# A change to a kernel

A Trainium2 kernel in raw Bass for eight cores. Each change is traced through the code before it is run; then its result is given, and at the end why.

## The inputs

From the reference program:

~~~python
kernel_name = 'mk_adaln_d2_jaxref_r8_e6a54d'
~~~

The reference program's inputs, by name, type and shape, before any split over the cores:

~~~text
L0_attn_x: float32 [8, 512, 128]
L0_attn_W_qkv: float32 [128, 384]
L0_attn_b_qkv: float32 [384]
L0_attn_W_out: float32 [128, 128]
L0_attn_b_out: float32 [128]
L0_ffn_gate_w: float32 [8, 128]
L0_ffn_rms_w: float32 [128]
L0_ffn_W1: float32 [8, 352, 128]
L0_ffn_W2: float32 [8, 352, 128]
L0_ffn_W3: float32 [8, 128, 352]
L0_c: float32 [8, 128]
L0_wmod: float32 [128, 768]
L1_attn_Wq: float32 [128, 128]
L1_attn_bq: float32 [128]
L1_attn_Wk: float32 [128, 128]
L1_attn_bk: float32 [128]
L1_attn_Wv: float32 [128, 1024]
L1_attn_bv: float32 [1024]
L1_attn_gamma: float32 [128]
L1_attn_beta: float32 [128]
L1_ffn_w_gate: float32 [352, 128]
L1_ffn_w_up: float32 [352, 128]
L1_ffn_w_down: float32 [128, 352]
L1_c: float32 [8, 128]
L1_wmod: float32 [128, 768]
~~~

## The kernel

This version passes the check below. Parts that the changes do not touch are left out, as marked.

~~~python
import math
from contextlib import ExitStack
import concourse.bass as bass
from concourse import mybir
F32 = mybir.dt.float32
F32R = mybir.dt.float32r
BF16 = mybir.dt.bfloat16
U32 = mybir.dt.uint32
ALU = mybir.AluOpType
ACT = mybir.ActivationFunctionType
AX = mybir.AxisListType
CORES = 8
P = 128
S, D = 512, 128
TB = S // P
E, DE = 8, 352
EH = E // 2
CH = [128, 128, 96]
# ... lines 19 to 36 stand in the diff
        self.keep = {"MC": 13 * BANK, "HT": 38 * BANK, "M": 4 * BANK, "KB": 2 * BANK, "K": 2 * BANK, "Q": BANK,
                     "S": [0] * self.tiles if causal else [2 * BANK, 0, 0, 0]}
        self.score_rows = [[(3, 0)], [(2, 0)], [(1, 0), (0, 256)]] if causal else [[(q, 0)] for q in reversed(range(TB))]
        self.score_tiles = [(n, i) for n in range(len(self.score_rows)) for i in range(self.per)]
        self.units = [[(0, 0)], [(1, 0)], [(2, 0), (3, 256)]] if causal else [[(k, 0)] for k in range(TB)]
        starts = [sum(self.width(v) for v in range(u)) for u in range(len(self.units))]
        self.starts, self.columns = starts, starts[-1] + self.width(len(self.units) - 1)
# ... lines 44 to 51 stand in the diff
        k, c = self.units[u][-1]
        return c + S - self.first_query(k)
    def tasks(self, early, between):
        order, behind, credit = list(early), [], 0.0
        given, cost = 1.2, {"T": 1.0, "PV": 0.5 if self.causal else 0.8, "OT": 1.0}
        def follow():
            nonlocal credit
            credit += given
            while behind and credit >= cost[behind[0][0]]:
                credit -= cost[behind[0][0]]
                order.append(behind.pop(0))
            credit = min(credit, given)
        last = len(self.score_tiles) - 1
        for s in range(self.tiles):
            for n, tile in enumerate(self.score_tiles):
                order.append(("S", s, *tile))
                if n == 1 and s:
                    order.append(("M", s - 1))
                follow()
                if n == 2 and s:
# ... lines 72 to 83 stand in the diff
        while rest:
            order += new[:2] + rest[:1]
            new, rest = new[2:], rest[1:]
        return order + new
    def second(self, s):
        heads = range(s * self.per, (s + 1) * self.per)
        g, full = heads[-1] // 4, heads[-1] % 4 == 3
        order = []
# ... lines 92 to 101 left out
class Slots:
    def __init__(self, banks, ready, read, kinds, layers):
        self.banks, self.count, self.ready, self.read, self.kinds = banks, len(read), ready, read, kinds
        tasks = [(layer, task) for layer, tasks in layers for task in tasks if task[0] in kinds]
        assert len(set(tasks)) == len(tasks)
        self.number = {task: n for n, task in enumerate(tasks)}
class Slot:
# ... lines 109 to 111 left out
        self.bank, self.read = self.slots.banks[:, which, :], self.slots.read[which]
    def wait_free(self, pe):
        wait(pe, self.read, self.n // self.slots.count)
    def made(self, instruction):
        instruction.then_inc(self.slots.ready, 1)
    def wait_ready(self, engine):
        engine.wait_ge(self.slots.ready, self.n + 1)
    def wait_read(self, engine):
        engine.wait_ge(self.read, self.n // self.slots.count + 1)
def columns(half):
# ... lines 122 to 125 left out
def wait_all(engine, waits):
    for semaphore, value in waits:
        engine.wait_ge(semaphore, value)
class Steps:
    def __init__(self, engine, semaphore):
        self.engine, self.semaphore, self.n = engine, semaphore, 0
# ... lines 132 to 137 left out
        self.nc, self.zeros, self.ready = nc, zeros, ready
    def keep(self, pe, bank, columns):
        pe.wait_ge(self.ready, 1)
        for first in range(0, columns, BANK):
            n = min(BANK, columns - first)
            self.nc.tensor.matmul(bank[:, 0:n], self.zeros[:, 0:P], self.zeros[:, 0:n], start=True, stop=True)
def spread(row, blocks=TB):
# ... lines 145 to 147 left out
        last = nc.vector.bn_stats(stats[:, t, :], source(t))
    steps.then(last)
    for t in blocks:
        last = nc.vector.bn_aggr(mv[:, t, :], stats[:, t, :])
# ... lines 152 to 154 left out
        last = nc.vector.tensor_scalar(out[:, t, :], source[:, t, :], mv[:, t, 0:1], rstd[:, t:t + 1],
                                       ALU.subtract, ALU.mult)
    return last
class Rstd:
# ... lines 159 to 162 left out
    def ask(self, variance, eps):
        self.asked += 1
        self.nc.vector.tensor_scalar(variance, variance, eps, None, ALU.add).then_inc(self.var_ready, 1)
# ... lines 166 to 177 left out
        last = nc.vector.scalar_tensor_tensor(out[:, t, :], source[:, t, :], mv[:, t, 0:1], mods[:, 1, :],
                                              ALU.subtract, ALU.mult)
# ... lines 180 to 182 left out
        last = nc.vector.scalar_tensor_tensor(out[:, t, :], out[:, t, :], rstd[:, t:t + 1], mods[:, 0, :],
                                              ALU.mult, ALU.add)
# ... lines 185 to 189 left out
class Quantizer:
    STEPS, SIZE = 8, 4
# ... lines 192 to 230 left out
class AttentionPhase:
    def __init__(self, nc, sb, sem, att, shared, w):
        self.nc, self.att, self.shared, self.w = nc, att, shared, w
        name = att.name
        self.stats = sb(f"{name}_stats", [P, TB, 6])
        self.mv = sb(f"{name}_mv", [P, TB, 2])
        self.rstd = sb(f"{name}_rstd", [P, TB])
        self.vaug = sb(f"{name}_vaug", [P, TB, att.heads, SPARE])
# ... lines 239 to 245 stand in the diff
    def transposed(self, h, u):
        att = self.att
        s, i = divmod(h, att.per)
        return (s * len(att.units) + u) * att.per + i
    def transposed_bank(self, n):
        banks, last = self.shared["banks"], self.transposed(self.att.heads - self.att.per, 0)
        if n < last + T_BANKS:
# ... lines 253 to 261 stand in the diff
        ident = sh["ident"]
        qs, hT, pt, pv = sh["qs"], sh["hT"], sh["pt"], sh["pv"]
        dk = att.dk
        if kind in self.KINDS:
            slot = self.slot(kind, *k)
            bank = slot.bank
            if kind == "HT":
                if k[0] == 0 and not att.causal:
                    sh["clock"].keep(pe, pv, att.keep["HT"])
                pe.wait_ge(sem["hn_ready"], k[0] + 1)
# ... lines 272 to 287 left out
            if kind == "M":
# ... lines 289 to 291 left out
                pe.wait_ge(sem["max_ready"], k[0] + 1)
            if kind == "OT":
                pe.wait_ge(sem["ot_ready"], sum(k) + 1)
            if kind == "P1":
                for g in range(att.groups):
                    self.slot("OT", g, *(k if len(att.halves(g)) > 1 else ())).wait_read(pe)
# ... lines 298 to 304 left out
        if kind in ("QB", "KB"):
            part = columns(k[0])
            last = nc.tensor.matmul(bank[:, part], w["wqk"][:, int(kind == "KB"), :], hT[:, part],
# ... lines 308 to 320 stand in the diff
                                        start=True, stop=True)
# ... lines 322 to 332 stand in the diff
                                        sh["identr"][:, :], start=True, stop=True)
        if kind == "T":
            h, u = k
            n = self.transposed(h, u)
            s = h // att.per
            if h % att.per == 0 and u == 0:
# ... lines 339 to 355 stand in the diff
            if kb == 0:
                self.slot("V", 0).wait_read(pe)
                wait_all(pe, w["vaug_ready"])
                wait(pe, sem["ot_ready"], g)
            u, c = att.place[kb]
            if att.causal:
                pe.wait_ge(sem["masked"], TB * g + kb + 1)
            else:
                pe.wait_ge(sem["p_ready"], self.transposed(4 * g + 3, u) + 1)
            first = att.first_query(kb)
# ... lines 366 to 390 left out
        if kind in self.KINDS:
            slot.made(last)
    def scalar(self, act, kind, *k):
        nc, att, sh, w, sem = self.nc, self.att, self.shared, self.w, self.sem
        if kind == "HT":
# ... lines 396 to 398 left out
            scale, bias = w["affine"]
            part = columns(k[0])
            nc.scalar.activation(sh["hT"][:, part], slot.bank[:, part], ACT.Identity, bias=bias, scale=scale)\
                .then_inc(slot.read, 1)
        if kind in ("QB", "KB"):
            side = int(kind == "KB")
# ... lines 405 to 407 left out
            bias = w["bqk"][:, side:side + 1]
            part = columns(k[0])
            nc.scalar.activation(sh["parts"][:, side, 0, part], slot.bank[:, part], ACT.Identity, bias=bias)\
                .then_inc(sem["high_ready"], 1)
        if kind == "Q":
            slot = self.slot(kind, *k)
# ... lines 414 to 425 stand in the diff
            g = h // 4
            act.wait_ge(sem["t_ready"], n + 1)
            if h % 4 == 0 and u == 0:
                wait(act, sem["pv_ready"], g - 1)
            width, start = att.width(u), att.starts[u]
            nc.scalar.activation(sh["pt"][:, g % 2, h % 4, start:start + width], self.transposed_bank(n)[0][:, 0:width],
                                 ACT.Exp)\
                .then_inc(sem["p_ready"], 1)
        if kind == "PV" and k[1] == TB - 1:
            g = k[0]
            act.wait_ge(sem["pv_ready"], g + 1)
            if g:
                self.slot("OT", g - 1).wait_ready(act)
            for half in att.halves(g):
                part = slice(att.blocks(*half)[0] * P, (att.blocks(*half)[-1] + 1) * P)
                nc.scalar.activation(sh["ot"][:, part], sh["pv"][:, part], ACT.Copy).then_inc(sem["ot_ready"], 1)
        if kind == "P1":
            slot = self.slot(kind, *k)
            slot.wait_ready(act)
            part = slice(att.blocks(*k)[0] * P, (att.blocks(*k)[-1] + 1) * P)
# ... lines 446 to 454 stand in the diff
        if kind in ("QB", "KB"):
            side = int(kind == "KB")
            dve.wait_ge(sem["high_ready"], len(HALVES) * (1 - side) + k[0] + 1)
            part = columns(k[0])
# ... lines 459 to 467 stand in the diff
                last = nc.vector.tensor_tensor(
                    self.vaug[:, t, :, 0:dk], bank[:, t * D:(t + 1) * D].rearrange("p (h d) -> p h d", d=dk),
                    w["bv"][:, :].rearrange("p (h d) -> p h d", d=dk), ALU.add)
            last.then_inc(slot.read, 1)
        if kind == "S":
# ... lines 473 to 480 stand in the diff
                                                          sh["mask"][:, S - keys:S], 1.0, LOWEST, ALU.add, ALU.max, top)
                else:
                    last = nc.vector.tensor_reduce(top, bank[:, c:c + keys], AX.X, ALU.max)
            last.then_inc(slot.read, 1)
        if kind == "MP":
# ... lines 486 to 492 stand in the diff
            dve.wait_ge(sem["max_chain"], s + 1)
            nc.vector.tensor_tensor(parts[:, :, :, 1], self.max[:, s, :, :], parts[:, :, :, 0].bitcast(F32),
                                    ALU.subtract).then_inc(sem["max_ready"], 1)
        if kind == "M":
            s = k[0]
            nc.vector.tensor_tensor(qs[:, s, :], qs[:, s, :].bitcast(F32), bank, ALU.add).then_inc(slot.read, 1)
        if kind == "OT":
            g = k[0]
            if att.causal:
                blocks = att.blocks(*k[1:])
                part = slice(blocks[0], blocks[-1] + 1)
# ... lines 504 to 510 left out
            if g:
                self.slot("OT", g - 1).wait_read(dve)
            nc.vector.reciprocal(r, o[:, :, :, dk]).then_inc(sem["rec_ready"], 1)
            dve.wait_ge(sem["rec_ready"], sum(k) + 1)
            nc.vector.tensor_tensor(dst.rearrange("p q (h d) -> p q h d", d=dk), o[:, :, :, 0:dk],
                                    r.unsqueeze(3).broadcast_to(list(r.shape) + [dk]), ALU.mult)\
                .then_inc(slot.read, 1)
        if kind == "P2":
            wait_all(dve, w["x_biased"])
            part = slice(att.blocks(*k)[0], att.blocks(*k)[-1] + 1)
            nc.vector.tensor_tensor(sh["X"][:, part, :], sh["X"][:, part, :],
                                    bank.rearrange("p (t d) -> p t d", t=TB)[:, part], ALU.add).then_inc(slot.read, 1)
    def gpsimd(self, pool, kind, *k):
        if kind == "T" and self.att.causal and k[0] % 4 == 3:
            att, (h, u) = self.att, k
            g = h // 4
            pool.wait_ge(self.sem["p_ready"], self.transposed(h, u) + 1)
            for kb, c in att.units[u]:
                start = att.starts[u] + c
                p = self.shared["pt"][:, g % 2, :, start:start + P]
                self.nc.gpsimd.affine_select(p, p, [[0, 4], [1, P]], ALU.is_ge, 0.0, base=0, channel_multiplier=-1)\
                    .then_inc(self.sem["masked"], 1)
class MoePhase:
    def __init__(self, nc, sb, sem, shared, w):
        self.nc, self.shared, self.w = nc, shared, w
        banks = shared["banks"]
# ... lines 537 to 549 left out
        self.hot = sb("moe_hot", [P, TB, 2, E])
# ... lines 551 to 553 left out
        self.sem = {n: sem(f"moe_{n}") for n in (
            "chain", "h_ready", "yn_ready", "yT_ready", "y_high_ready", "y_low_ready", "turned", "routed",
            "gap_ready", "half_ready", "gh_chain", "x_gh_ready", "ug_ready", "silu_ready", "hid_ready",
            "down_ready", "down_read")}
    def down_bank(self, e, t):
        return self.misc if e == E - 1 and t < TB // 2 else self.down
    def tensor(self, pe, fp4):
        nc, w, sem, ident = self.nc, self.w, self.sem, self.shared["ident"]
# ... lines 562 to 615 left out
        nc, w, sem = self.nc, self.w, self.sem
# ... lines 617 to 638 left out
        nc, w, sem, X = self.nc, self.w, self.sem, self.shared["X"]
# ... lines 640 to 716 left out
    def gpsimd(self, pool):
        nc, sem, X, mods = self.nc, self.sem, self.shared["X"], self.w["mods"]
        self.w["rstd"].gpsimd(pool, self.rstd[:, 0, :], self.mv[:, 0, :, 1])
        for half in HALVES:
            part = slice(half[0], half[-1] + 1)
# ... lines 722 to 730 left out
        self.nc, self.shared, self.w, self.bank = nc, shared, w, bank
        self.quantize = Quantizer(nc, lambda n, *a: sb("w4_" + n, *a), sem("w4_quantized"), 3 * D)
        self.turned, self.read = sem("w4_turned"), sem("w4_read")
# ... lines 734 to 737 left out
        for step in range(Quantizer.STEPS):
# ... lines 739 to 754 left out
        w, bank = self.w[self.NAMES[n]], self.bank
# ... lines 756 to 762 left out
class Fp4Phase:
    HB = 2
    def __init__(self, nc, sb, sem, shared, w, attention):
        self.nc, self.shared, self.w, self.attention = nc, shared, w, attention
        HB = self.HB
# ... lines 768 to 778 left out
        self.sem = {n: sem(f"f_{n}") for n in (
            "chain", "stored")}
    def slot(self, *task):
        return Slot(self.shared["slots"], "c", *task)
    def half(self, h):
        return range(self.HB * h, self.HB * (h + 1))
    def tensor(self, pe, kind, k, n=0):
        nc, w, sem, ident = self.nc, self.w, self.sem, self.shared["ident"]
        if kind not in ("XT", "GU", "GV", "TR", "DN"):
            return
        slot = self.slot(kind, k)
        bank = slot.bank
# ... lines 791 to 824 left out
    def scalar(self, act, kind, k, n=0):
        nc, sem = self.nc, self.sem
# ... lines 827 to 830 left out
        if kind not in ("XT", "GU", "TR"):
# ... lines 832 to 834 left out
        slot = self.slot(kind, k)
# ... lines 836 to 852 left out
    def norm(self, dve, k, n):
        nc, w, X, blocks = self.nc, self.w, self.shared["X"], self.half(k)
        part = slice(blocks[0], blocks[-1] + 1)
        attn, mods = self.shared["attn"][:, part, :], w["mods"]
        done = self.sem["chain"]
        if n == 0:
            self.attention.slot("OT", k).wait_read(dve)
# ... lines 860 to 880 left out
    def vector(self, dve, kind, k, n=0):
        nc, w, sem, X = self.nc, self.w, self.sem, self.shared["X"]
# ... lines 883 to 893 left out
        if kind == "GV":
# ... lines 895 to 897 left out
            nc.vector.tensor_tensor(self.hid[:, k, :], self.silu[:, k, :], slot.bank[:, 0:DE], ALU.mult)\
                .then_inc(slot.read, 1)
        if kind == "TR" and k == TB - 1:
# ... lines 901 to 905 left out
            nc.vector.tensor_copy(self.hidT[0:CH[2], k % 2, 2, :], src[0:CH[2], 2, :]).then_inc(slot.read, 1)
        if kind == "X":
            slot = self.slot("DN", k)
            part = slice(self.HB * k, self.HB * (k + 1))
            slot.wait_ready(dve)
            nc.vector.tensor_tensor(X[:, part, :], X[:, part, :],
                                    slot.bank[:, 0:self.HB * D].rearrange("p (t d) -> p t d", d=D), ALU.add)\
                .then_inc(slot.read, 1)
    def gpsimd(self, pool, kind, k, n=0):
        if kind == "F1" and n == 3:
            part = slice(self.HB * k, self.HB * (k + 1))
            self.w["rstd"].gpsimd(pool, self.rstd[:, part], self.mv[:, part, 1])
    def sync(self, sp, out):
        for k in range(TB // self.HB):
            self.slot("DN", k).wait_read(sp)
            part = slice(self.HB * k, self.HB * (k + 1))
            sp.dma_start(out.rearrange("(t p) d -> p t d", p=P)[:, part, :], self.shared["X"][:, part, :])\
                .then_inc(self.sem["stored"], 16)
        sp.wait_ge(self.sem["stored"], 16 * (TB // self.HB))
# ... lines 925 to 939 stand in the diff
    sized = Fp4Phase.NORM + Quantizer.SIZE
    c_tasks[at:at] = norm[0][:sized]
    at = len(c_tasks) - 1 - c_tasks[::-1].index(("T", L1.heads - 1, len(L1.units) - 1))
    c_tasks[at:at] = norm[0][sized:]
    at = c_tasks.index(("OT", 1))
    c_tasks[at:at] = [("XT", 0)]
    c_tasks += [("GU", 0), *norm[1][0:2], ("GV", 0), norm[1][2], ("GU", 1), norm[1][3], ("GV", 1)]
    first = [hidden[t][n] for n in range(Quantizer.STEPS) for t in range(2)]
    for step in norm[1][4:]:
# ... lines 949 to 954 left out
    with ExitStack() as ctx:
        def sb(n, shape, dt=F32):
            return ctx.enter_context(nc.sbuf_tensor(n, shape, dt))
        def sem(n):
            return ctx.enter_context(nc.semaphore(n))
        banks = ctx.enter_context(nc.psum_tensor("banks", [P, 8, BANK], F32))[:, :, :]
        layers = [("a", a_tasks), ("c", c_tasks)]
        slots = [Slots(banks[:, 0:S_BANKS, :], sem("scores_ready"), [sem(f"scores{n}_read") for n in range(S_BANKS)],
                       ("KB", "S", "GU", "GV", "TR"), layers),
                 Slots(banks[:, 6:8, :], sem("misc_ready"), [sem(f"misc{n}_read") for n in range(2)],
                       ("MC", "MOD", "HT", "QB", "Q", "K", "V", "M", "OT", "P1", "P2", "XT", "DN"), layers)]
        X = sb("X", [P, TB, D])
# ... lines 967 to 976 stand in the diff
        zeros_bf16 = sb("zeros_bf16", [P, BANK], BF16)
        clock = sh["clock"] = Clock(nc, zeros_bf16, sem("zeros_bf16_ready"))
        modcol = sb("modcol", [P, 2])
# ... lines 980 to 982 left out
        loaded = {n: sem(f"{n}_loaded") for n in
# ... lines 984 to 994 left out
                    "places": sb(f"{n}_places", [P, 2, 2, P], F32R), "q_rows": sb(f"{n}_q_rows", [P, 4]),
                    "wv": sb(f"{n}_wv", [P, D]), "bv": sb(f"{n}_bv", [P, D])}
        a, c = layer_weights("a"), layer_weights("c")
        a["wo"], a["bo"] = sb("a_wo", [P, D]), sb("a_bo", [P, D])
        c["gamma"], c["beta"] = sb("c_gamma", [P, 1]), sb("c_beta", [P, 1])
# ... lines 1000 to 1007 stand in the diff
        with ExitStack() as until_moe:
            def msb(n, shape, dt=F32):
                return until_moe.enter_context(nc.sbuf_tensor(n, shape, dt))
            m = {"raw": msb("w12_raw", [P, 2, EH * DE]), "high": msb("w12_high", [P, 2, E * DE], F32R),
                 "low": msb("w12_low", [P, 2, E * DE], F32R), "w3": msb("w3", [P, 3, E, D])}
            with ExitStack() as first:
                def fsb(n, shape, dt=F32):
                    return first.enter_context(nc.sbuf_tensor(n, shape, dt))
                a_pt = fsb("a_pt", [P, 2, 4, L0.columns])
                A = AttentionPhase(nc, fsb, sem, L0, dict(sh, pt=a_pt), a)
# ... lines 1018 to 1024 stand in the diff
                moe = MoePhase(nc, ssb, sem, sh, m)
                f["wg_raw"], f["wu_raw"], f["wd_raw"] = (
                    ssb("wg_raw", [P, 3 * D]), ssb("wu_raw", [P, 3 * D]), ssb("wd_raw", [P, DE]))
                wv_wide, bv_wide = ssb("wv_wide", [P, 8 * D]), ssb("bv_wide", [P, 8 * D])
                c_places_raw = ssb("c_places_raw", [P, 2, 2, P])
                fp4_weights = Fp4Weights(nc, ssb, sem, sh, f, moe.misc)
        C.shared["pt"] = sb("c_pt", [P, 2, 4, L1.columns])
        fp4 = Fp4Phase(nc, sb, sem, sh, f, C)
# ... lines 1033 to 1046 stand in the diff
                 affine=(c["gamma"][:, 0:1], c["beta"][:, 0:1]), affine_ready=[(loaded["c_second"], 16 * C_SECOND)])
        m.update(small, mods=mods[:, 1], small_loaded=loaded["small"], SMALL=SMALL, low_ready=ready["low"],
                 w3_scaled=ready["w3"])
        f.update(raw_loaded=loaded["raw"], fp4_ready=fp4_weights.read, wd_scaled=ready["wd"], mods=mods[:, 3],
                 )
        column = lambda v: v.rearrange("(p a) -> p a", a=1)
        row = lambda v: v.rearrange("(a n) -> a n", a=1).broadcast_to([P, v.shape[0]])
# ... lines 1054 to 1062 left out
        block = ctx.enter_context(nc.Block())
        @block.sync
        def _(sp):
            sp.dma_start(X[:, :, :], i["x"].rearrange("(t p) d -> p t d", p=P)).then_inc(loaded["x"], 16)
            for dst, src in ((sh["ident"][:, :], i["ident"]), (a["wqk"][:, :, :], i["a_wqk"]),
# ... lines 1068 to 1074 stand in the diff
                             (a["wo"][:, :], i["W_out"]), (a["bo"][:, :], row(i["b_out"]))):
                sp.dma_start(dst, src).then_inc(loaded["second"], 16)
            for n, src in enumerate(("W1T", "W2T")):
                sp.dma_start(m["raw"][:, n, :], i[src][:, 0:EH * DE]).then_inc(loaded["w12_first"], 16)
            for k in range(3):
                sp.dma_start(m["w3"][0:CH[k], k, :, :], i["W3T"][k * P:k * P + CH[k]]).then_inc(loaded["w3"], 16)
            for dst, src in ((small["router"][:, :], i["routerT"]), (small["rms"][:, :], column(i["rms_w"])),
# ... lines 1082 to 1088 stand in the diff
                    sp.wait_ge(ready["low"], EH)
                    for n, src in enumerate(("W1T", "W2T")):
                        sp.dma_start(m["raw"][:, n, :], i[src][:, EH * DE:]).then_inc(loaded["w12_second"], 16)
            x_updated.wait_read(sp)
            sp.wait_ge(ready["raw_zeros"], 2)
            for n, src in (("wg_raw", i["w_gate"]), ("wu_raw", i["w_up"])):
                for k in range(3):
                    sp.dma_start(f[n][0:CH[k], k * D:(k + 1) * D], src[k * P:k * P + CH[k], :])\
                        .then_inc(loaded["raw"], 16)
            sp.dma_start(f["wd_raw"][:, :], i["w_down"]).then_inc(loaded["raw"], 16)
            for dst, src in ((wv_wide[:, :], i["Wv"]), (bv_wide[:, :], row(i["bv"])),
                             (c_places_raw[:, :, :, :], i["c_places"]), (c["beta"][:, :], column(i["beta"])),
                             (c["gamma"][:, :], column(i["gamma"]))):
                sp.dma_start(dst, src).then_inc(loaded["c_second"], 16)
            fp4.sync(sp, out)
        @block.gpsimd
        def _(pool):
            def zeros(n, phase):
                dk = phase.att.dk
                nc.gpsimd.memset(phase.maxparts[:, :, :, :].bitcast(F32), 0.0).then_inc(ready[f"{n}_zeros"], 1)
                nc.gpsimd.memset(phase.vaug[:, :, :, dk + 1:SPARE], 0.0).then_inc(ready[f"{n}_zeros"], 1)
                nc.gpsimd.memset(phase.vaug[:, :, :, dk], 1.0).then_inc(ready[f"{n}_zeros"], 1)
# ... lines 1111 to 1118 left out
            nc.gpsimd.memset(sh["mask"][:, 0:S - P], 0.0).then_inc(ready["mask_zeros"], 1)
            zeros("a", A)
            rstd.gpsimd(pool, A.rstd[:, :], A.mv[:, :, 1])
            for kind, *k in a_tasks:
                if kind == "GATES":
                    for n in range(4):
                        Slot(slots, "a", "MOD", n).wait_read(pool)
                    rows = mods[0:1, :, :, :]
                    scales, gates = rows[:, :, 1, :], rows[:, :, 2, :]
                    steps = Steps(pool, mod_chain)
                    nc.gpsimd.tensor_scalar(scales, scales, 1.0, None, ALU.add).then_inc(ready["modrows"], 1)
# ... lines 1130 to 1138 left out
                    pool.dma_start(mods[:, :, :, :].rearrange("p n k d -> p (n k d)"), row(modrows_dram))\
                        .then_inc(loaded["mods"], 16)
                if kind == "WO":
                    pool.wait_ge(loaded["mods"], 16)
                    pool.wait_ge(loaded["second"], 16 * SECOND)
# ... lines 1144 to 1147 left out
                    pool.wait_ge(A.sem["hn_ready"], len(HALVES))
# ... lines 1149 to 1154 left out
                elif kind == "W3":
                    pool.wait_ge(loaded["w3"], 48)
# ... lines 1157 to 1170 left out
            nc.gpsimd.tensor_copy(c["places"][:, :, :, :], c_places_raw[:, :, :, :]).then_inc(ready["c_places"], 1)
            ones = sh["ident"][:, :].rearrange("p (t a c) -> p a t c", t=2, a=2)
# ... lines 1173 to 1186 left out
            for half in HALVES:
                part = slice(half[0], half[-1] + 1)
# ... lines 1189 to 1193 left out
        def _(dve):
# ... lines 1195 to 1212 left out
                    nc.vector.tensor_copy(a["places"][:, :, :, :], places_raw).then_inc(ready["a_places"], 1)
# ... lines 1214 to 1230 left out
            for half, n in zip(HALVES, asked):
                rstd.wait(dve, n)
                normalize(nc, hn, hn, C.mv, C.rstd, half).then_inc(C.sem["hn_ready"], 1)
# ... lines 1234 to 1238 left out
        def _(act):
            def high(act, e):
                act.wait_ge(loaded["w12_second" if e >= EH else "w12_first"], 32)
# ... lines 1242 to 1244 left out
            for dst, src in ((cT[:, 0, :], i["c0T"]), (cT[:, 1, :], i["c1T"])):
                act.dma_start(dst, src).then_inc(loaded["c"], 16)
            for n in range(2):
                act.dma_start(wmod[:, n, :], i[f"wmod{n}"]).then_inc(loaded[f"wmod{n}"], 16)
            act.wait_ge(loaded["c"], 32)
# ... lines 1250 to 1252 left out
            for kind, *k in a_tasks:
                if kind == "HT":
                    Slot(slots, "a", "MC", 0).wait_read(act)
                if kind == "HIGH":
                    high(act, *k)
                elif kind == "MOD":
                    slot = Slot(slots, "a", kind, *k)
                    slot.wait_ready(act)
                    nc.scalar.activation(mods[0:1, k[0], :, :].rearrange("p k d -> p (k d)"), slot.bank[0:1, 0:3 * D],
                                         ACT.Copy).then_inc(slot.read, 1)
# ... lines 1263 to 1272 left out
        def _(pe):
            for kind, *k in a_tasks:
                if kind in ("MC", "MOD"):
                    slot = Slot(slots, "a", kind, *k)
                    slot.wait_free(pe)
                    if kind == "MC":
                        clock.keep(pe, sh["pv"], L0.keep["MC"])
                        pe.wait_ge(ready["silu"], 1)
                        pe.wait_ge(loaded["wmod0"], 16)
# ... lines 1282 to 1284 left out
                    else:
                        n, half = divmod(k[0], 2)
                        if n:
                            pe.wait_ge(loaded["wmod1"], 16)
# ... lines 1289 to 1291 left out
                else:
                    if kind == "V":
                        pe.wait_ge(loaded["second"], 16 * SECOND)
# ... lines 1295 to 1298 left out
def kernel(**inputs):
    import ml_dtypes
    import numpy as np
    import concourse.bacc as bacc
# ... lines 1303 to 1308 stand in the diff
            for n, part in enumerate(parts):
# ... lines 1310 to 1316 stand in the diff
            for h in range(att.heads):
                slope = np.float32(2.0 ** (-0.5 * (h + 1)))
# ... lines 1319 to 1340 stand in the diff
    later = np.triu(np.full((P, P), -1e30, np.float32), 1)
# ... lines 1342 to 1354 stand in the diff
        "iota": lay(np.broadcast_to(np.arange(E, dtype=np.float32), (P, E))),
        "mask": later,
    }
    cores = [dict(arrays, x=lay(x["L0_attn_x"][n]), c0T=lay(x["L0_c"][n:n + 1].T), c1T=lay(x["L1_c"][n:n + 1].T))
# ... lines 1359 to 1367 left out
~~~

## The check

Each version is built for the chip and then run in the instruction-level simulator with its race detector on. The run must end, and the outputs must be finite and agree with the reference within bounds. A version can fail by a data race, a semaphore race, a deadlock, NaN or inf, wrong values, a read of memory that it has not written, or a refusal by the build. The simulator fills memory that was never written with NaN and refuses most reads of bytes that still belong to an earlier tile. The race detector takes semaphore waits and drains, with what follows from them, as order. Queue order serves between TensorE's matmuls and transposes, except in the row-tile case below; on another engine it does not order a compute instruction's write after an earlier compute instruction's read, whatever the distance. It also counts as data races, when nothing orders them, two engines on one PSUM bank and 32-partition quadrant, reads included; two matmuls from different row tiles of one tiling mode into one bank and quadrant; and two Pool instructions in which different Q7 cores both read or both write the same 16 partitions, the cores being counted from each operand's start partition. A wait on an engine's compute instruction covers its earlier compute instructions. Most reads of SBUF or PSUM bytes last written under another tensor's name are refused, padding included.

## Change 1, to the kernel above

~~~diff
--- before.py
+++ after.py
@@ -19,18 +19,21 @@
 FP4 = 16
 SPARE = 32
 BANDS = 3
+SUMS = 4
+HEAD_KEYS = 12
 HALVES = (range(0, TB // 2), range(TB // 2, TB))
 BANK = 512
 S_BANKS, T_BANKS = 3, 2
 RING = S_BANKS + T_BANKS
-SUMS = 2 * S_BANKS
 class Attention:
     def __init__(self, name, heads, causal):
         self.name, self.heads, self.causal = name, heads, causal
         self.dk = D // heads
         self.rows = 2 + 3 * self.dk + (2 if causal else 0)
-        self.block = 32 if self.rows <= 32 else 64
-        self.per = P // self.block
+        self.block = 28 if causal else 64
+        self.per = 4 if causal else 2
+        assert self.rows <= self.block
+        self.used = self.per * self.block
         self.tiles = heads // self.per
         self.groups = heads // 4
         self.scale = 1.0 / math.sqrt(self.dk)
@@ -44,8 +47,6 @@
         self.place = {k: (u, starts[u] + c) for u, unit in enumerate(self.units) for k, c in unit}
     def keys(self, q):
         return P * (q + 1) if self.causal else S
-    def masked_score(self, s, i, q):
-        return s * TB * self.per + (self.per * (TB - 1 - q) + i if q > 1 else 2 * self.per + 2 * i + 1 - q)
     def first_query(self, k):
         return P * k if self.causal else 0
     def width(self, u):
@@ -72,12 +73,14 @@
                     behind = self.merge(behind, self.second(s - 1))
                 if n == 2 and s and s + 1 < self.tiles:
                     order.append(("Q", s + 1))
-                if n == last and s + 2 < self.tiles:
-                    order.append(("K", s + 2))
+                if s and s + 1 < self.tiles:
+                    order += self.keys_made(s + 1, n - last // 2)
                 order += between.get((s, n), [])
             order.append(("MP", s))
         order.append(("M", self.tiles - 1))
         return order + self.merge(behind, self.second(self.tiles - 1))
+    def keys_made(self, s, step):
+        return [("K", s)] * (step == 0) + [("KE", s, step)] * (step in range(self.per))
     def merge(self, behind, new):
         n = max([0] + [n + 1 for n, x in enumerate(behind) if x[0] == "T"])
         order, rest = behind[:n], behind[n:]
@@ -239,7 +242,7 @@
         self.maxparts = shared["maxparts"]
         self.max = sb(f"{name}_negmax", [P, att.tiles, TB, att.per])
         self.sem = {n: sem(f"{name}_{n}") for n in (
-            "masked", "hn_ready", "high_ready", "max_chain", "max_ready", "t_ready", "p_ready",
+            "masked", "keys_ready", "hn_ready", "high_ready", "max_chain", "max_ready", "t_ready", "p_ready",
             "pv_ready", "ot_ready", "rec_ready")}
     def slot(self, *task):
         return Slot(self.shared["slots"], self.att.name, *task)
@@ -253,9 +256,8 @@
             return banks[:, S_BANKS + n % T_BANKS, :], n + 1 - T_BANKS
         j = (n - last) % RING
         return banks[:, S_BANKS + (last + j) % T_BANKS if j < T_BANKS else j - T_BANKS, :], n + 1 - RING
-    def head_rows(self, h):
-        first = h % self.att.per * self.att.block
-        return slice(first, first + self.att.rows)
+    def head_keys(self, h):
+        return self.shared["head_keys"][:, h % HEAD_KEYS, :]
     KINDS = ("HT", "QB", "KB", "Q", "K", "V", "S", "M", "OT", "P1", "P2")
     def tensor(self, pe, kind, *k):
         nc, att, sh, w, sem = self.nc, self.att, self.shared, self.w, self.sem
@@ -308,13 +310,13 @@
                                     start=True, stop=True)
         if kind in ("Q", "K"):
             side, rows = int(kind == "K"), slice(32 * k[0], 32 * (k[0] + 1))
-            bands = att.causal and kind == "Q"
+            consts = att.causal
             for part in range(2):
                 last = nc.tensor.matmul(bank, w["places"][rows, side, part, :], sh["parts"][rows, side, part, :],
-                                        start=part == 0, stop=part == 1 and not bands)
-            if bands:
-                rows = slice(rows.start, rows.start + BANDS)
-                last = nc.tensor.matmul(bank, sh["bands"][rows, 0:P], sh["bands"][rows, P:P + S], start=False, stop=True)
+                                        start=part == 0, stop=part == 1 and not consts)
+            if consts:
+                last = nc.tensor.matmul(bank, sh["consts"][:, side, 0:P], sh["consts"][:, side, P:P + S],
+                                        start=False, stop=True)
         if kind == "V":
             for t in range(TB):
                 last = nc.tensor.matmul(bank[:, t * D:(t + 1) * D], hT[:, t * P:(t + 1) * P], w["wv"][:, :],
@@ -322,11 +324,14 @@
         if kind == "S":
             s, n, i = k
             self.slot("Q", s).wait_read(pe)
-            self.slot("K", s).wait_read(pe)
-            rows = self.head_rows(i)
+            h = s * att.per + i
+            if i == att.per - 1:
+                self.slot("K", s).wait_read(pe)
+            else:
+                pe.wait_ge(sem["keys_ready"], s * (att.per - 1) + i + 1)
             for q, c in att.score_rows[n]:
-                last = nc.tensor.matmul(bank[:, c:c + att.keys(q)], qs[rows, s, q * P:(q + 1) * P],
-                                        sh["ks"][rows, s, 0:att.keys(q)], start=True, stop=True)
+                last = nc.tensor.matmul(bank[:, c:c + att.keys(q)], qs[:, s, q * P:(q + 1) * P],
+                                        self.head_keys(h)[:, 0:att.keys(q)], start=True, stop=True)
         if kind == "M":
             for q in range(TB):
                 last = nc.tensor.matmul(bank[:, q * P:(q + 1) * P], self.maxparts[:, k[0] % 2, q, :],
@@ -339,17 +344,10 @@
                 self.slot("M", s).wait_read(pe)
             bank, before = self.transposed_bank(n)
             wait(pe, sem["p_ready"], before)
-            rows = self.head_rows(h)
             for kb, c in att.units[u]:
                 first = att.first_query(kb)
-                if att.causal:
-                    banded = slice(rows.start, rows.stop + BANDS)
-                    last = nc.tensor.matmul(bank[:, c:c + P], sh["ks"][banded, s, kb * P:(kb + 1) * P],
-                                            qs[banded, s, first:first + P], start=True, stop=True)
-                    first, c = first + P, c + P
-                if first < S:
-                    last = nc.tensor.matmul(bank[:, c:c + S - first], sh["ks"][rows, s, kb * P:(kb + 1) * P],
-                                            qs[rows, s, first:S], start=True, stop=True)
+                last = nc.tensor.matmul(bank[:, c:c + S - first], self.head_keys(h)[:, kb * P:(kb + 1) * P],
+                                        qs[:, s, first:S], start=True, stop=True)
             last.then_inc(sem["t_ready"], 1)
         if kind == "PV":
             g, kb = k
@@ -414,12 +412,20 @@
             slot.wait_ready(act)
             nc.scalar.activation(sh["qs"][:, k[0], :], slot.bank, ACT.Identity, bias=w["q_rows"][:, k[0]:k[0] + 1])\
                 .then_inc(slot.read, 1)
-        if kind == "K" and not att.causal:
-            slot = self.slot(kind, *k)
-            slot.wait_ready(act)
-            wait_all(act, w["k_rows_ready"])
-            nc.scalar.activation(sh["ks"][:, k[0], :], slot.bank, ACT.Identity, bias=w["k_rows"])\
-                .then_inc(slot.read, 1)
+        if kind == "KE":
+            s, i = k
+            slot, h = self.slot("K", s), s * att.per + i
+            if h >= HEAD_KEYS:
+                act.wait_ge(sem["t_ready"], self.transposed(h - HEAD_KEYS, len(att.units) - 1) + 1)
+            if i == 0:
+                slot.wait_ready(act)
+                wait_all(act, w["hot_ready"])
+            out, hot = self.head_keys(h), w["hot"][:, i:i + 1]
+            if att.causal:
+                last = nc.scalar.activation(out, slot.bank, ACT.Copy, scale=hot)
+            else:
+                last = nc.scalar.activation(out, slot.bank, ACT.Identity, bias=w["k_rows"][:, i:i + 1], scale=hot)
+            last.then_inc(slot.read if i == att.per - 1 else sem["keys_ready"], 1)
         if kind == "T":
             h, u = k
             n = self.transposed(h, u)
@@ -446,9 +452,9 @@
             nc.scalar.activation(sh["hT"][:, part], slot.bank[:, part], ACT.Copy).then_inc(slot.read, 1)
     def vector(self, dve, kind, *k):
         nc, att, sh, w, sem = self.nc, self.att, self.shared, self.w, self.sem
-        qs, ks = sh["qs"], sh["ks"]
+        qs = sh["qs"]
         dk = att.dk
-        if kind in ("QB", "KB", "V", "S", "M", "OT", "P2") or kind == "K" and att.causal:
+        if kind in ("QB", "KB", "V", "S", "M", "OT", "P2"):
             slot = self.slot(kind, *k)
             bank = slot.bank
             slot.wait_ready(dve)
@@ -459,9 +465,6 @@
             nc.vector.scalar_tensor_tensor(sh["parts"][:, side, 1, part], bank[:, part], w["bqk"][:, side:side + 1],
                                            sh["parts"][:, side, 0, part].bitcast(F32), ALU.add, ALU.subtract)\
                 .then_inc(slot.read, 1)
-        if kind == "K" and att.causal:
-            wait_all(dve, w["k_rows_ready"])
-            nc.vector.tensor_tensor(ks[:, k[0], :], bank, w["k_rows"], ALU.add).then_inc(slot.read, 1)
         if kind == "V":
             wait_all(dve, w["bv_ready"])
             for t in range(TB):
@@ -473,8 +476,8 @@
             s, n, i = k
             for q, c in att.score_rows[n]:
                 keys, top = att.keys(q), self.max[:, s, q, i:i + 1]
-                sums = sh["sums"][:, att.masked_score(s, i, q) % SUMS, 0:keys]
                 if att.causal:
+                    sums = sh["sums"][:, att.score_tiles.index((n, i)) % SUMS, c:c + keys]
                     if (s, n, i) == (0, 0, 0):
                         wait_all(dve, w["mask_ready"])
                     last = nc.vector.tensor_tensor_reduce(sums, bank[:, c:c + keys],
@@ -486,7 +489,7 @@
             s = k[0]
             for tile in att.score_tiles:
                 self.slot("S", s, *tile).wait_read(dve)
-            parts = self.maxparts[:, s % 2, :, :].rearrange("p q (h r) -> p q h r", h=4)[:, :, 0:4:4 // att.per, :]
+            parts = self.maxparts[:, s % 2, :, 0:att.used].rearrange("p q (h r) -> p q h r", h=att.per)
             if s == 0:
                 wait_all(dve, w["maxparts_ready"])
             nc.vector.tensor_copy(parts[:, :, :, 0], self.max[:, s, :, :]).then_inc(sem["max_chain"], 1)
@@ -925,15 +928,17 @@
 def adaln_two_layers(nc, i, out):
     L0, L1 = Attention("a", 16, True), Attention("c", 8, False)
     early = [("HT", 0), ("HT", 1), ("KB", 0), ("KB", 1), ("QB", 0), ("QB", 1), ("K", 0)]
+    a_keys, c_keys = ([("KE", 0, i) for i in range(att.per)] for att in (L0, L1))
     between = {
-        (0, 1): [("Q", 1), ("HIGH", 0), ("LOW", 0)], (0, 2): [("K", 1)],
-        (0, 3): [("MOD", 1), ("HIGH", 1), ("LOW", 1)], (0, 5): [("MOD", 2), ("HIGH", 2), ("LOW", 2)],
+        (0, 1): [("Q", 1), ("HIGH", 0), ("LOW", 0)], (0, 2): [("K", 1), ("KE", 1, 0), ("KE", 1, 1)],
+        (0, 3): [("KE", 1, 2), ("KE", 1, 3), ("MOD", 1), ("HIGH", 1), ("LOW", 1)], (0, 5): [("MOD", 2), ("HIGH", 2), ("LOW", 2)],
         (0, 7): [("MOD", 3), ("HIGH", 3), ("LOW", 3)], (0, 9): [("V", 0)], (0, 10): [("GATES", 0)], (2, 1): [("WO", 0)],
         (2, 4): [("W3", 0, 0)], (2, 7): [("W3", 0, 1)], (2, 10): [("W3", 1, 0)],
         (3, 1): [("W3", 1, 1)], (3, 4): [("W3", 2, 0)], (3, 7): [("W3", 2, 1)]}
-    a_tasks = L0.tasks([("MC", 0)] + early + [("Q", 0), ("MOD", 0)], between)
+    a_tasks = L0.tasks([("MC", 0)] + early + [("Q", 0)] + a_keys + [("MOD", 0)], between)
     a_tasks += [("P1", 0), ("P1", 1), ("P2", 0), ("P2", 1)]
-    c_tasks = L1.tasks(early + [("Q", 0)], {(0, 1): [("K", 1), ("Q", 1)], (0, 4): [("V", 0)]})
+    c_tasks = L1.tasks(early + [("Q", 0)] + c_keys,
+                       {(0, 1): [("K", 1), ("KE", 1, 0), ("KE", 1, 1), ("Q", 1)], (0, 4): [("V", 0)]})
     norm = [[("F1", k, n) for n in range(Fp4Phase.NORM + Quantizer.STEPS)] for k in range(2)]
     hidden = [[("FQ", t, n) for n in range(Quantizer.STEPS)] for t in range(TB)]
     at = c_tasks.index(("M", L1.tiles - 1)) + 1
@@ -967,10 +972,10 @@
         sh = {
             "slots": slots, "banks": banks, "pv": banks[:, 5, :], "X": X,
             "ident": sb("ident", [P, P]), "identr": sb("identr", [P, P], F32R),
-            "mask": sb("mask", [P, S]), "bands": sb("bands", [P, P + S], BF16), "sums": sb("sums", [P, SUMS, S], BF16),
+            "mask": sb("mask", [P, S]), "consts": sb("consts", [P, 2, P + S], BF16), "sums": sb("sums", [P, SUMS, S], BF16),
             "hn": sb("hn", [P, TB, D]), "hT": sb("hT", [P, S]),
             "parts": sb("parts", [P, 2, 2, S], F32R), "maxparts": sb("maxparts", [P, 2, TB, P], F32R),
-            "qs": sb("qs", [P, 4, S], F32R), "ks": sb("ks", [P, 4, S], F32R),
+            "qs": sb("qs", [P, 4, S], F32R), "head_keys": sb("head_keys", [P, HEAD_KEYS, S], F32R),
             "ot": sb("ot", [P, S]), "rec": sb("rec", [P, 16]), "attn": sb("attn", [P, TB, D]),
         }
         power = sb("power", [P, TB])
@@ -1000,8 +1005,9 @@
         c["heads"] = sb("c_heads", [P, 8, 2, 2, L1.dk + 1])
         sign = c["heads"][0:1, :, :, :, :].rearrange("p r a t c -> p (r a t c)")[:, 0:4 * D]\
             .rearrange("p (n d) -> p n d", n=4)
-        c_ones = sb("c_ones", [P, 1])
-        c["k_rows"] = c_ones[:, 0:1]
+        a["hot"] = sb("a_hot", [P, L0.per])
+        c_hot = sb("c_hot", [P, 2, L1.per])
+        c["hot"], c["k_rows"] = c_hot[:, 0, :], c_hot[:, 1, :]
         f = {"wg": sb("wgT", [P, DE]), "wu": sb("wuT", [P, DE]), "wd": sb("wdT", [P, 3, D])}
         small = {"router": sb("router", [P, E]), "rms": sb("rms", [P, 1]), "iota": sb("iota", [P, E])}
         C = AttentionPhase(nc, sb, sem, L1, dict(sh), c)
@@ -1018,7 +1024,6 @@
                 spare = a_pt[:, 1, :, :].rearrange("p h c -> p (h c)")
                 wmod = spare[:, 0:12 * D].rearrange("p (k c) -> p k c", k=2)
                 places_raw = spare[:, 12 * D:12 * D + 4 * P].rearrange("p (k n c) -> p k n c", k=2, n=2)
-                a["k_rows"] = fsb("a_k_rows", [P, S])[:, :]
             with ExitStack() as second:
                 def ssb(n, shape, dt=F32):
                     return second.enter_context(nc.sbuf_tensor(n, shape, dt))
@@ -1033,14 +1038,14 @@
         FIRST, PLACES, SECOND, SMALL, RAW, C_FIRST, C_SECOND = 3, 5, 4, 3, 7, 4, 5
         a.update(ident_ready=[(loaded["first"], 16 * FIRST)], qk_ready=[(ready["a_scaled"], 2)],
                  places_ready=[(ready["a_places"], 1), (loaded["places"], 16 * PLACES)],
-                 k_rows_ready=[(loaded["places"], 16 * PLACES)],
+                 hot_ready=[(loaded["places"], 16 * PLACES)],
                  v_ready=[(loaded["second"], 16 * SECOND)], bv_ready=[(loaded["second"], 16 * SECOND)],
                  mask_ready=[(loaded["places"], 16 * PLACES), (ready["mask_zeros"], 1)],
                  vaug_ready=[(ready["a_zeros"], 3)], maxparts_ready=[(ready["a_zeros"], 3)],
                  out_ready=[(ready["wo"], 1)], x_biased=[(ready["x_biased"], 1)],
                  affine=(modcol[:, 1:2], modcol[:, 0:1]), affine_ready=[])
         c.update(ident_ready=[], qk_ready=[(ready["c_scaled"], 2)], places_ready=[(ready["c_places"], 1)],
-                 k_rows_ready=[(loaded["c_first"], 16 * C_FIRST)],
+                 hot_ready=[(loaded["c_first"], 16 * C_FIRST)],
                  v_ready=[(ready["fold"], 2)], bv_ready=[(ready["fold"], 2)],
                  heads_ready=[(ready["c_heads"], 4)],
                  vaug_ready=[(ready["c_zeros"], 3)], maxparts_ready=[(ready["c_zeros"], 3)],
@@ -1068,7 +1073,7 @@
                              (a["bqk"][:, :], i["a_bqk"])):
                 sp.dma_start(dst, src).then_inc(loaded["first"], 16)
             for dst, src in ((places_raw, i["a_places"]), (a["q_rows"][:, :], i["a_q_rows"]),
-                             (a["k_rows"], i["a_k_rows"]), (sh["bands"][:, :], i["a_bands"]),
+                             (a["hot"][:, :], i["a_hot"]), (sh["consts"][:, :, :], i["a_consts"]),
                              (sh["mask"][:, S - P:S], i["mask"])):
                 sp.dma_start(dst, src).then_inc(loaded["places"], 16)
             for dst, src in ((a["wv"][:, :], i["a_wv"]), (a["bv"][:, :], row(i["a_bv"])),
@@ -1082,7 +1087,7 @@
                              (small["iota"][:, :], i["iota"])):
                 sp.dma_start(dst, src).then_inc(loaded["small"], 16)
             for dst, src in ((c["wqk"][:, :, :], i["c_wqk"]), (c["bqk"][:, :], i["c_bqk"]),
-                             (c["q_rows"][:, :], i["c_q_rows"]), (c_ones[:, :], i["c_ones"])):
+                             (c["q_rows"][:, :], i["c_q_rows"]), (c_hot[:, :, :], i["c_hot"])):
                 sp.dma_start(dst, src).then_inc(loaded["c_first"], 16)
             for kind, *k in a_tasks:
                 if kind == "LOW" and k[0] == EH - 1:
@@ -1303,6 +1308,8 @@
     from concourse.bass_utils import run_bass_kernel_spmd
     x = {k: np.asarray(v) for k, v in inputs.items()}
     lay = np.ascontiguousarray
+    def pad(v, axis=0):
+        return np.concatenate([v, np.zeros([P - n if a == axis else n for a, n in enumerate(v.shape)], v.dtype)], axis)
     def places(att):
         out = np.zeros((att.tiles, att.per, att.dk, 2, 2, att.per, att.block), np.float32)
         for side, parts in enumerate(((0, 0, 1), (0, 1, 0))):
@@ -1310,7 +1317,7 @@
                 for head in range(att.per):
                     for j in range(att.dk):
                         out[:, head, j, side, part, head, 2 + n * att.dk + j] = 1.0
-        return out.reshape(P, 2, 2, P)
+        return pad(out.reshape(P, 2, 2, att.used), 3)
     def query_rows(att):
         out = np.zeros((att.per, att.block, att.tiles), np.float32)
         if att.causal:
@@ -1319,22 +1326,32 @@
                 mantissa, exponent = math.frexp(slope)
                 high = math.ldexp(round(mantissa * 2 ** 12), exponent - 12)
                 out[h % att.per, att.rows - 2:att.rows, h // att.per] = high, slope - high
-        return out.reshape(P, att.tiles)
-    def key_rows(att, tokens):
-        out = np.zeros((att.per, att.block, tokens), np.float32)
-        out[:, 0:2] = 1.0
-        if att.causal:
-            out[:, att.rows - 2:att.rows] = np.arange(tokens)
-            for j in range(BANDS):
-                out[:, att.rows + j] = np.arange(tokens) % P // 32 == j + 1
-        return out.reshape(P, tokens)
-    def bands(att):
-        out = np.zeros((att.tiles, P // att.tiles, P + S), np.float32)
-        for j in range(BANDS):
-            for i in range(att.per):
-                out[:, j, i * att.block + att.rows + j] = 1.0
-            out[:, j, P:] = np.where(np.arange(S) % P // 32 <= j, -1e30, 0.0)
-        return out.reshape(P, P + S).astype(ml_dtypes.bfloat16)
+        return pad(out.reshape(att.used, att.tiles))
+    def hot(att):
+        out = np.zeros((att.per, att.block, att.per), np.float32)
+        for i in range(att.per):
+            out[i, :, i] = 1.0
+        out = out.reshape(att.used, att.per)
+        return np.concatenate([out, np.ones((P - att.used, att.per), np.float32)])
+    def ones(att):
+        out = np.zeros((att.per, att.block, att.per), np.float32)
+        for i in range(att.per):
+            out[i, 0:2, i] = 1.0
+        return out.reshape(P, att.per)
+    def consts(att):
+        rows = np.zeros((P, 2, P), np.float32)
+        values = np.zeros((P, 2, S), np.float32)
+        at, part = np.arange(S), np.arange(S) % P // 32
+        for n in range(TB * BANDS):
+            kb, j = divmod(n, BANDS)
+            rows[n, :, att.used + n] = 1.0
+            values[n, 0] = np.where((at // P == kb) & (part <= j), -1e30, 0.0)
+            values[n, 1] = (at // P == kb) & (part == j + 1)
+        for first in range(0, att.used, att.block):
+            rows[-3, 1, first:first + 2] = 1.0
+            rows[-2:, 1, first + att.rows - 2:first + att.rows] = 1.0
+        values[-3, 1], values[-2, 1], values[-1, 1] = 1.0, at % 256, at // 256 * 256
+        return np.concatenate([rows, values], 2).astype(ml_dtypes.bfloat16)
     def pair(queries, keys):
         return lay(np.stack([queries, keys], -2 if queries.ndim == 2 else -1))
     L0, L1 = Attention("a", 16, True), Attention("c", 8, False)
@@ -1342,13 +1359,13 @@
     W, b = x["L0_attn_W_qkv"], x["L0_attn_b_qkv"]
     arrays = {
         "a_wqk": pair(W[:, 0:D], W[:, D:2 * D]), "a_bqk": pair(b[0:D], b[D:2 * D]),
-        "a_places": places(L0), "a_q_rows": query_rows(L0), "a_k_rows": key_rows(L0, S), "a_bands": bands(L0),
+        "a_places": places(L0), "a_q_rows": query_rows(L0), "a_hot": hot(L0), "a_consts": consts(L0),
         "a_wv": lay(W[:, 2 * D:]), "a_bv": lay(b[2 * D:]), "W_out": x["L0_attn_W_out"], "b_out": x["L0_attn_b_out"],
         "routerT": lay(x["L0_ffn_gate_w"].T), "rms_w": x["L0_ffn_rms_w"],
         "W1T": lay(x["L0_ffn_W1"].reshape(E * DE, D).T), "W2T": lay(x["L0_ffn_W2"].reshape(E * DE, D).T),
         "W3T": lay(x["L0_ffn_W3"].transpose(2, 0, 1)), "wmod0": x["L0_wmod"], "wmod1": x["L1_wmod"],
         "c_wqk": pair(x["L1_attn_Wq"], x["L1_attn_Wk"]), "c_bqk": pair(x["L1_attn_bq"], x["L1_attn_bk"]),
-        "c_places": places(L1), "c_q_rows": query_rows(L1), "c_ones": key_rows(L1, 1),
+        "c_places": places(L1), "c_q_rows": query_rows(L1), "c_hot": lay(np.stack([hot(L1), ones(L1)], 1)),
         "Wv": x["L1_attn_Wv"], "bv": x["L1_attn_bv"], "gamma": x["L1_attn_gamma"], "beta": x["L1_attn_beta"],
         "w_gate": x["L1_ffn_w_gate"], "w_up": x["L1_ffn_w_up"], "w_down": x["L1_ffn_w_down"],
         "ident": np.eye(P, dtype=np.float32),
~~~

### Trace

1. Hunks in order.
 - Constants: `SUMS` goes 6 → 4, and `HEAD_KEYS = 12` is new.
 - Attention: `block` is 28/64, with `per` and `used`.
 - Task order: K moves, and KE tasks are added through `keys_made`.
 - A `keys_ready` semaphore and `head_keys(h)` are added.
 - PE Q/K: a `consts` matmul replaces `bands`.
 - PE S and T contract over all 128 rows of `qs` and a per-head key buffer.
 - ACT gains KE, and DVE loses K.
 - The `sums` index changes, and `maxparts` is viewed through `used`.
 - Schedules are altered.
 - SBUF: `ks` → `head_keys`, `bands` → `consts`, `a_k_rows` and `c_ones` → hot tensors.
 - Wait lists, DMA lists and host arrays follow.

2. Shapes. L0 has dk 8, rows 2+24+2 = 28, block 28, per 4, used 112, tiles 4. L1 has dk 16, rows 50, block 64, per 2, used 128, tiles 4. The assert holds for both. `places` reshapes to (128,2,2,112) and pads axis 3 to 128. `query_rows` pads 112 → 128 rows. For L1 the pads are empty. `c_hot` is a stack of two [128,2] on axis 1, which is [P,2,2].

3. Constant rows. `rows[n, :, att.used + n] = 1.0` for n = 0..11 fills outputs 112..123, and contraction rows 125..127 serve side 1 only. A key row gets 1 at `first`, `first+1`, and position at 26 and 27. Can bf16 hold the positions? `at % 256` is at most 255 and `at // 256 * 256` is 0 or 256, both exact. The feature rows are 2..25, so nothing collides. Outputs 124..127 are written as zero by the padded places, so no row is unwritten.

4. Does the mask now hurt S, which formerly left the band rows out? Key row (kb,j) is 1 for part j+1 of block kb, and query row is -1e30 for part ≤ j of block kb. The product is nonzero only where the key lies in a later 32-part of the same block, a truly masked pair. The mask then adds another -1e30, giving at worst about -2e30, finite in fp32 and bf16. `hot` is 1 on rows 112..127, so every head keeps the bands. Other heads' rows are multiplied by 0 and are finite. In T the exp of -1e30 is 0, and the triangle inside a part still goes through `affine_select`.

5. PE accumulation in Q/K. Two matmuls use rows 32k..32k+31, then one uses all 128 rows with `start=False`. Are these different row tiles? They are different tiling modes and their rows overlap, so the rule on row tiles of one mode does not apply. All 128 partitions and 512 columns were written by the group's first matmul, so has_written is set everywhere and the third adds.

6. KE as an ACT instruction: PSUM in, SBUF F32R out, with `scale=hot` a [P,1] pointer; the Trainium skill's ScalarE page allows scale and bias as per-partition pointers. Causal uses Copy without bias; the other uses Identity with `k_rows[:, i:i+1]`, which is `ones(L1)`: 1 in rows 0,1 of block i. That is the old key constant, limited to the head.

7. Semaphores. For s = 0, i = 0,1,2 increments `keys_ready` to 3, and i = 3 increments the slot's read. S waits `s * (att.per - 1) + i + 1`: s=0,i=0 → 1; s=2,i=1 → 8; s=3,i=2 → 12. S with i = 3 waits for K's read. L1 waits 1..4 for i = 0. T follows S on PE, so it is covered. Only ACT increments `keys_ready`.

8. Overwriting head keys. Heads 12..15 take slots 0..3. KE(3,0) waits `t_ready` ≥ transposed(0,2)+1 = 9, and KE(3,3) waits 12. Earlier S reads precede those T on the PE queue. Layer c uses slots 0..7: ACT has passed every T wait of layer a by then, so all PE reads of the old data are complete.

9. Can KE(3,·) deadlock? The last index is 11, so `last // 2` = 5. At s=2, n=5 come K(3) and KE(3,0), and n=6,7,8 give KE 1,2,3. `second(0)` is merged at s=1, n=2; with 1.2 credit per tile, its 12 T are placed by s=2, n=0 if they lead it. The inside of `second` is left out. These precede KE(3,0) on both queues. KE(2,·) at s=1 needs no such wait. KE(1,·) comes from `between`, KE(0,·) from `a_keys`. L1 has last 7: K and KE0 at n=3, KE1 at n=4, for s+1 = 2, 3.

10. Could PE block on K's misc bank while ACT has T tasks before the last KE? That needs two misc tasks between K and the last KE. For s=2 the order is M(1), OT(0), Q(3), K(3), KE.., then M(2) at s=3. For s=1 only T fall in n=5..8. In the prologue Q(0) takes the other bank and MOD(0) comes after all KE. At (0,2)/(0,3) MOD(1) follows KE(1,3). In L1 one OT at most can fall between. No cycle shows.

11. `sums` reuse. The index is tile position mod 4, with 12 tiles per s, so it runs on across s. Does anything order the write of tile t after that of t-4? DVE waits for the ready of tile t; PE made it only after `wait_free` saw the read of slot t-3, and a wait covers DVE's earlier instructions. The double tile writes columns 0:256 and 256:384, which are disjoint. Four suffices.

12. `maxparts` view: columns 0:112 as 4×28, elements 0 and 1, match query rows 28h and 28h+1; L1 gives 0 and 64. Columns 112..127 stay zero, so M leaves the bands alone. Both phases keep their memset.

13. DMA counts: places list 5 = PLACES; c_first list 4 = C_FIRST. `hot_ready` names these. PE's wait for `places_ready` lies in left-out lines; that list includes `loaded["places"]`, which covers `consts`.

14. Space in the first scope, printed tensors in bytes: `sh` 65,088; power, zeros and modcol 1,048; mods 6,144; layer weights 8,240; wo, bo, gamma and beta 1,032; c_heads 2,176; hots 32; f 4,352; small 68; C 4,368; m 68,608; a_pt 40,960; A 8,592. The sum is 210,708 against about 212,800 (about 208 KiB), leaving about 2,100 for left-out items such as `cT`. The MoE scope's total cannot be formed. No refusal follows from printed lines, but this is the tightest place.

15. Left-out dispatch: KE passes through `tensor` and `vector` without matching a branch. Layer c's dispatch lines are not shown. No printed line still reads `ks`, `bands` or `k_rows` whole.

16. Weighing. No printed fault is found. The riskiest new access is KE(3,i) overwriting slots 0..3, closed by `act.wait_ge(sem["t_ready"], self.transposed(h - HEAD_KEYS, len(att.units) - 1) + 1)`. The residual risk is SBUF space in unseen tensors, which would be a build refusal. The forecast is a pass.

Verdict before the run: it passes the check (chance of passing: 79 in 100).

### Result

The version passed the check. It also gave the right result on a Trainium2 chip.

## Why change 1 passed

A near version failed with a data race:

~~~text
PsumBankConflict: PSUM bank conflict (core 0): PE WRITE(banks) and the earlier PE WRITE(banks) both use PSUM bank 6, partitions 0-31, and nothing orders them: the earlier instruction is PE instruction #39 and engine PE is only synchronized with PE instructions through #34. PSUM collision: two Tensor Engine matmuls from different row tiles (stationary operands at SBUF partitions 32 and 0, tiling mode 32x128) write the same PSUM bank quadrant (partitions 0-127 and 0-127) without ordering. The PE array runs different row tiles of one tiling mode concurrently; on trn2 this is NRT error 1004 (PSUM_COLLISION) at 4 or more fp32 columns per matmul and silently wrong sums at 1-2 columns.
[cut]
~~~

From that version to this one:

~~~diff
--- before.py
+++ after.py
@@ -20,5 +20,5 @@
 SPARE = 32
 BANDS = 3
-CONSTS = TB * BANDS + 3
+SUMS = 4
 HEAD_KEYS = 12
 HALVES = (range(0, TB // 2), range(TB // 2, TB))
@@ -48,7 +48,4 @@
     def keys(self, q):
         return P * (q + 1) if self.causal else S
-    def sums(self, q):
-        first = sum(self.keys(p) for p in range(q))
-        return slice(first, first + self.keys(q))
     def first_query(self, k):
         return P * k if self.causal else 0
@@ -481,5 +478,5 @@
                 keys, top = att.keys(q), self.max[:, s, q, i:i + 1]
                 if att.causal:
-                    sums = sh["sums"][:, (s * att.per + i) % 2, att.sums(q)]
+                    sums = sh["sums"][:, att.score_tiles.index((n, i)) % SUMS, c:c + keys]
                     if (s, n, i) == (0, 0, 0):
                         wait_all(dve, w["mask_ready"])
@@ -976,5 +973,5 @@
             "slots": slots, "banks": banks, "pv": banks[:, 5, :], "X": X,
             "ident": sb("ident", [P, P]), "identr": sb("identr", [P, P], F32R),
-            "mask": sb("mask", [P, S]), "consts": sb("consts", [CONSTS, 2, P + S], BF16), "sums": sb("sums", [P, 2, L0.columns], BF16),
+            "mask": sb("mask", [P, S]), "consts": sb("consts", [P, 2, P + S], BF16), "sums": sb("sums", [P, SUMS, S], BF16),
             "hn": sb("hn", [P, TB, D]), "hT": sb("hT", [P, S]),
             "parts": sb("parts", [P, 2, 2, S], F32R), "maxparts": sb("maxparts", [P, 2, TB, P], F32R),
@@ -1343,6 +1340,6 @@
         return out.reshape(P, att.per)
     def consts(att):
-        rows = np.zeros((CONSTS, 2, P), np.float32)
-        values = np.zeros((CONSTS, 2, S), np.float32)
+        rows = np.zeros((P, 2, P), np.float32)
+        values = np.zeros((P, 2, S), np.float32)
         at, part = np.arange(S), np.arange(S) % P // 32
         for n in range(TB * BANDS):
~~~

The riskiest place is the third matmul of a causal Q or K group. The first two contract over `rows = slice(32 * k[0], 32 * (k[0] + 1))`; for `k[0] = 1` they sit in the row tile at partition 32. The third adds `sh["consts"]` into the same bank.

`"consts": sb("consts", [P, 2, P + S], BF16)` gives it 128 contraction rows, so it fills the whole array and is not a second row tile of the 32-row mode. Queue order then serves. The group's first matmul wrote all 128 partitions and 512 columns, so `start=False` adds.

The near version had `CONSTS = TB * BANDS + 3`, 15 rows from partition 0. That fits a 32-row tile at 0, which matches "stationary operands at SBUF partitions 32 and 0, tiling mode 32x128" on bank 6. The message names no source lines; the likely pair is a `places` matmul at 32 and the `consts` matmul of task 1. With `k[0] = 0` all three would share tile 0.

The kernel before the change was protected by `slice(rows.start, rows.start + BANDS)`, which kept the bands in the group's own row tile.

The rule, that different row tiles of one mode may not write one bank and quadrant unordered, is in the check's text, the message and the PSUM page, which also reports the error measured on silicon. No chip run of the near version is shown.

The trace in hindsight. Step 5 decided it: it asked whether the 32-row and 128-row matmuls are row tiles of one mode and found that they are not. Recounted: the 12 T fit by s=2, n=0 from a carried credit of 1.2, the waits in step 8 are 9 and 12, and the tensors listed in step 14 total 210,708 bytes, with `mods`, `wqk` and `bqk` sized from their uses, since their allocations are left out. Steps 9 and 10 rest partly on the left-out body of `second`, step 13 on an unseen PE wait, and step 14 on unseen tensors. The pass settles that the space suffices and that the task order does not deadlock in the simulator; the chip run agrees with the result.

To carry over. When a matmul with a different contraction height or start partition joins an accumulation group, work out the row tile and tiling mode of each member; a short operand at partition 0 can collide with a 32-row one at partition 32, while a full 128-row one does not.
